# A change to a kernel

A Trainium2 kernel in Tile for eight cores. Each change is traced through the code before it is run; then its result is given, and at the end why.

## The inputs

From the reference program:

~~~python
kernel_name = 'mk_adaln_d1_jaxref_r4_392f64'
~~~

The reference program's inputs, by name, type and shape, before any split over the cores:

~~~text
L0_attn_x: bfloat16 [8, 512, 256]
L0_attn_gamma_h: bfloat16 [256]
L0_attn_wq_h: bfloat16 [256, 512]
L0_attn_wkv_h: bfloat16 [256, 1024]
L0_attn_wo_h: bfloat16 [512, 256]
L0_attn_ln_g: bfloat16 [256]
L0_attn_ln_b: bfloat16 [256]
L0_attn_wqkv_l: bfloat16 [256, 1536]
L0_attn_wo_l: bfloat16 [512, 256]
L0_attn_rt_q: bfloat16 [256]
L0_attn_rt_kv: bfloat16 [256]
L0_ffn_W_fc: bfloat16 [1024, 256]
L0_ffn_W_proj: bfloat16 [256, 1024]
L0_c: bfloat16 [8, 256]
L0_wmod: bfloat16 [256, 1536]
~~~

## The kernel

This version passes the check below.

~~~python
import contextlib
import ml_dtypes
import numpy as np
import concourse.bass as bass
import concourse.tile as tile
from concourse import mybir
from concourse.replica_groups import get_cc_xor_peer_info
F32 = mybir.dt.float32
BF = mybir.dt.bfloat16
ACT = mybir.ActivationFunctionType
ALU = mybir.AluOpType
AX = mybir.AxisListType
NT, D, H, DH, INNER, NSEL, FF = 512, 256, 8, 64, 512, 256, 1024
NB = NT // 128
EPS = 1e-5
BETA, THRESHOLD, STEPS = 0.9, 1.0, 5
NEG = -1e30
TIE = -1e-37
def input_shard_spec():
    ax = ("core_a", "core_b", "hbm")
    return {"L0_attn_x": (ax, None, None), "L0_c": (ax, None), "L0_ffn_W_fc": (ax, None), "L0_ffn_W_proj": (None, ax)}
def _spike_count(y):
    mem, n = 0.0, 0
    for _ in range(STEPS):
        mem = BETA * mem + y - (1.0 if mem > THRESHOLD else 0.0) * THRESHOLD
        n += mem > THRESHOLD
    return n
def _spike_thresholds():
    out = []
    for k in range(1, STEPS + 1):
        lo, hi = 0.0, 2.0 * THRESHOLD
        for _ in range(100):
            mid = 0.5 * (lo + hi)
            lo, hi = (mid, hi) if _spike_count(mid) < k else (lo, mid)
        out.append(lo)
    return out
C_ID, C_IOTA, C_TIE, C_NM, C_SEL = 0, 128, 384, 1280, 1792
C_END = C_SEL + 4 * 5 * 128
def _constants():
    c = np.zeros((128, C_END), np.float32)
    p = np.arange(128)
    c[:, C_ID : C_ID + 128] = np.eye(128)
    c[:, C_IOTA : C_IOTA + 256] = np.arange(256)[None]
    c[:, C_TIE : C_TIE + 896] = np.where(np.arange(896)[None] > p[:, None] + 384, TIE, 0.0)
    nm = c[:, C_NM : C_NM + 512].reshape(128, 4, 2, 64)
    for b in range(NB):
        if b + 1 < NB:
            nm[64:, b, :, 4 + b + 1] = 1.0
        if b >= 1:
            nm[:64, b, :, 8 + b - 1] = 1.0
    sel = c[:, C_SEL : C_SEL + 2560].reshape(2, 64, 4, 5, 128)
    for j in range(4):
        sel[:, 4 + j, :, j, 64:] = NEG
        sel[:, 8 + j, :, j, :64] = NEG
    for i in range(4):
        sel[:, i, i] = 1.0
    return c.astype(ml_dtypes.bfloat16)
def kernel(tc, ins, outs):
    nc = tc.nc
    out = outs[0]
    g = {k.removeprefix("L0_").removeprefix("attn_"): v for k, v in ins.items()}
    const_d = nc.inline_tensor(_constants(), name="own_consts")
    pe, dve, act, pool = nc.tensor, nc.vector, nc.scalar, nc.gpsimd
    with tc.sbuf_pool(name="w", bufs=1) as W, tc.psum_pool(name="ps", bufs=8) as PS:
        def sb(shape, dt, name):
            return W.tile(shape, dt, name=name)
        def bank(dt=F32, shape=(128, 512)):
            return PS.tile(list(shape), dt, name="ps", tag="ps")
        load = nc.sync.dma_start
        cT = sb([128, 2], BF, "cT")
        x = sb([128, NB, D], BF, "x")
        wmod = sb([128, 2, 6 * D], BF, "wmod")
        params = sb([128, 3, 2], BF, "params")
        rtc = sb([128, 2, 2], BF, "rtc")
        cst = sb([128, C_SEL], BF, "cst")
        wsh = sb([128, 2, D], BF, "wsh")
        wqkv = sb([128, 2, 3 * INNER], BF, "wqkv")
        wkvh = sb([128, 2, 2 * INNER], BF, "wkvh")
        wqh = sb([128, 2, INNER], BF, "wqh")
        wol = sb([128, 4, D], BF, "wol")
        woh = sb([128, 4, D], BF, "woh")
        xv = g["x"][0].rearrange("(n p) d -> p n d", p=128)
        wmv = g["wmod"].rearrange("(k p) n -> p k n", p=128)
        wqv = g["wqkv_l"].rearrange("(k p) n -> p k n", p=128)
        with nc.allow_non_contiguous_dma("256 two-byte elements"):
            load(cT[:], g["c"][0].rearrange("(k p) -> p k", p=128))
        load(cst[:, 0:128], const_d[:, 0:128])
        for hf in range(2):
            act.dma_start(x[:, 2 * hf : 2 * hf + 2], xv[:, 2 * hf : 2 * hf + 2])
        act.preload_act_table_set("natural_log_exp_and_others")
        load(wmod[:, :, : 2 * D], wmv[:, :, : 2 * D])
        with nc.allow_non_contiguous_dma("512 two-byte elements"):
            for i, n in enumerate(("rt_q", "rt_kv")):
                load(rtc[:, i, :], g[n].rearrange("(k p) -> p k", p=128))
        load(wsh[:, 0, :], g["ffn_W_fc"][:, :])
        load(wsh[:, 1, :].rearrange("p (k f) -> p k f", k=2), g["ffn_W_proj"].rearrange("(k p) f -> p k f", p=128))
        with nc.allow_non_contiguous_dma("768 two-byte elements"):
            for i, n in enumerate(("gamma_h", "ln_g", "ln_b")):
                load(params[:, i, :], g[n].rearrange("(k p) -> p k", p=128))
        load(cst[:, 128:], const_d[:, 128:C_SEL])
        load(wqkv[:, :, : 2 * INNER], wqv[:, :, : 2 * INNER])
        load(wmod[:, :, 2 * D :], wmv[:, :, 2 * D :])
        load(wkvh[:], g["wkv_h"].rearrange("(k p) n -> p k n", p=128))
        load(wqh[:], g["wq_h"].rearrange("(k p) n -> p k n", p=128))
        load(wqkv[:, :, 2 * INNER :], wqv[:, :, 2 * INNER :])
        sel = sb([128, 4, 5, 128], BF, "sel")
        load(sel[:], const_d[:, C_SEL:].rearrange("p (i j m) -> p i j m", i=4, j=5))
        load(wol[:], g["wo_l"].rearrange("(k p) n -> p k n", p=128))
        load(woh[:], g["wo_h"].rearrange("(k p) n -> p k n", p=128))
        idb = cst[:, C_ID : C_ID + 128]
        iota = cst[:, C_IOTA : C_IOTA + 256]
        nm = cst[:, C_NM : C_NM + 512].rearrange("p (b r c) -> p b r c", b=4, r=2)
        eps = sb([128, 1], F32, "eps")
        pool.memset(eps[:], EPS)
        zero = sb([128, 1], F32, "zero")
        pool.memset(zero[:], 0.0)
        ones = sb([128, 128], BF, "ones")
        pool.memset(ones[:], 1.0)
        def rsqrt(dst, src, bias, n):
            t = sb([128, n], F32, dst.tensor.name + "_ln")
            act.activation(t[:], src, ACT.Ln, bias=bias, scale=1.0)
            act.activation(dst, t[:], ACT.Exp, bias=zero[:], scale=-0.5)
        idf = sb([128, 128], F32, "idf")
        sg = sb([128, 2], F32, "sg")
        sgh = sb([128, 2], BF, "sgh")
        xT = sb([128, 2, NT], BF, "xT")
        st1 = sb([128, NB, 6], F32, "st1")
        mv1 = sb([128, NB, 2], F32, "mv1")
        r1 = sb([128, NB], F32, "r1")
        nv = sb([128, NB], F32, "nv")
        nm1 = sb([128, NB], F32, "nm1")
        nu = sb([128, NB], F32, "nu")
        sca = sb([128, 2, D], F32, "sca")
        wf = sb([128, 2, 2], F32, "wf")
        wd = sb([128, 2, 2, 2], F32, "wd")
        wp = sb([128, 3, 2, 2], BF, "wp")
        wsum = sb([128, 2], F32, "wsum")
        wgT = sb([128, 8, 4, 128], BF, "wgT")
        wmy = sb([128, 4, 128], BF, "wmy")
        par = sb([128, 6], F32, "par")
        S = sb([128, 2, NB], F32, "S")
        h = sb([128, NB, D], F32, "h")
        t1 = sb([128, NB, D], F32, "t1")
        sq = sb([128, D], F32, "sq")
        hs = sb([128, NB], F32, "hs")
        hss = sb([128, NB], F32, "hss")
        ms = sb([128, 2, NB], F32, "ms")
        rr = sb([128, 2, NB], F32, "rr")
        nmr = sb([128, NB], F32, "nmr")
        xl = sb([128, NB, D], BF, "xl")
        hr = sb([128, NB, D], BF, "hr")
        xlT = sb([128, 2, NT], BF, "xlT")
        v = sb([128, NB, H, DH + 1], BF, "v")
        hv = sb([128, 2, H, DH + 1], BF, "hv")
        nmh = sb([128, 2, 2, 64], BF, "nmh")
        PT = [sb([128, 4, 2, 384], BF, f"PT{j}") for j in range(NB)]
        every = sb([128, 8, NB, D], BF, "every")
        SR = {}
        def transpose_x(hf):
            ps = bank(BF)
            for k in range(2):
                for i in range(2):
                    pe.transpose(ps[:, (2 * k + i) * 128 : (2 * k + i + 1) * 128], x[:, 2 * hf + i, k * 128 : (k + 1) * 128], idb)
            act.copy(xT[:, :, hf * 256 : (hf + 1) * 256], ps[:].rearrange("p (k n) -> p k n", k=2))
        def mod_row(n):
            m1 = bank(F32, (128, D))
            for k in range(2):
                pe.matmul(m1[:], sgh[:, k : k + 1].to_broadcast([128, 128]), wmod[:, k, n * D : (n + 1) * D], start=k == 0, stop=k == 1)
            act.activation(sca[:, n, :], m1[:], ACT.Copy, bias=float(n))
        def center(b):
            dve.scalar_tensor_tensor(t1[:, b, :], x[:, b, :], mv1[:, b, 0:1], sca[:, 1, :], ALU.subtract, ALU.mult)
        def make_h(b):
            dve.scalar_tensor_tensor(h[:, b, :], t1[:, b, :], r1[:, b : b + 1], sca[:, 0, :], ALU.mult, ALU.add, accum_out=hs[:, b : b + 1])
            act.activation(sq[:], h[:, b, :], ACT.Square, accum_out=hss[:, b : b + 1])
        def warm_pe(n):
            ps = bank()
            for _ in range(n):
                pe.matmul(ps[:], ones[:], wmod[:, 0, 0:512], start=True, stop=True)
        P = [sb([128, NB, NSEL], BF, f"P{r}") for r in range(2)]
        after = sb([128, 2, NB, NT], BF, "after")
        negb = sb([128, NB], BF, "negb")
        for b in range(1, NB):
            pool.memset(negb[:, b : b + 1], -float(b))
        rank = sb([128, 2, NB], F32, "rank")
        def count(r, b):
            u = C_TIE + 384
            dve.scalar_tensor_tensor(after[:, r, b, 128 * b :], SR[r][:, 128 * b :], S[:, r, b : b + 1], cst[:, u : u + NT - 128 * b], ALU.subtract, ALU.is_gt, accum_out=rank[:, r, b : b + 1])
        def count_earlier(r):
            ps = bank(F32, (128, NB))
            for b in range(1, NB):
                for a in range(b):
                    pe.matmul(ps[:, b : b + 1], after[:, r, a, b * 128 : (b + 1) * 128], ones[:, 0:1], start=a == 0, stop=False)
                pe.matmul(ps[:, b : b + 1], ones[:], negb[:, b : b + 1], start=False, stop=True)
            return ps
        def place(r, b, ps=None):
            if b == 0:
                (pool if r == 0 else dve).tensor_scalar(P[r][:, 0, :], iota, rank[:, r, 0:1], None, ALU.is_equal)
            else:
                dve.tensor_scalar(P[r][:, b, :], iota, ps[:, b : b + 1], rank[:, r, b : b + 1], ALU.add, ALU.is_equal)
        def clear(j, side):
            lo, hi = ((0, 128 if j == 0 else 64), (256 if j == NB - 1 else 320, 384))[side]
            pool.memset(PT[j][:, :, :, lo:hi], 0.0)
        col = sb([128, 8], F32, "col")
        gab = sb([128, 2, 2], F32, "gab")
        sgn = sb([128, 2, 2], F32, "sgn")
        ga = sb([128, D], F32, "ga")
        dgb = sb([128, 2, 128], BF, "dgb")
        gbrow = sb([128, D], BF, "gbrow")
        def cond2_mm():
            pcol = bank(F32, (128, 8))
            for n in range(8):
                c0 = 2 * D + n * 128
                for k in range(2):
                    pe.matmul(pcol[:, n : n + 1], wmod[:, k, c0 : c0 + 128], sgh[:, k : k + 1], start=k == 0, stop=k == 1)
            return pcol
        def cond2(pcol):
            act.copy(col[:], pcol[:])
            pool.tensor_scalar(col[:, 4:6], col[:, 4:6], 1.0, None, ALU.add)
            gates = col[:].rearrange("p (a k) -> p a k", a=4)[:, 0::3, :]
            act.activation(gab[:], gates, ACT.Abs)
            pool.tensor_scalar(sgn[:], gates, 0.0, None, ALU.is_ge)
            pool.tensor_scalar(sgn[:], sgn[:], 2.0, -1.0, ALU.mult, ALU.add)
            pool.tensor_scalar(gab[:], gab[:], 0.25, None, ALU.max)
            pool.tensor_tensor(gab[:], gab[:], sgn[:], ALU.mult)
        def head():
            pool.memset(v[:, :, :, DH : DH + 1], 1.0)
            pool.memset(hv[:, :, :, DH : DH + 1], 1.0)
            pool.memset(nmh[:], 0.0)
            clear(0, 0)
            pool.tensor_copy(idf[:], idb)
            clear(0, 1)
            clear(1, 0)
            clear(1, 1)
            act.activation(sg[:], cT[:], ACT.Exp, bias=zero[:], scale=-1.0)
            transpose_x(0)
            for b in range(2):
                dve.bn_stats(st1[:, b, :], x[:, b, :])
            dve.tensor_scalar(sg[:], sg[:], 1.0, None, ALU.add)
            dve.reciprocal(sg[:], sg[:])
            dve.tensor_tensor(sgh[:], sg[:], cT[:], ALU.mult)
            for b in range(2, 4):
                dve.bn_stats(st1[:, b, :], x[:, b, :])
            for b in range(4):
                dve.bn_aggr(mv1[:, b, :], st1[:, b, :])
            pca = bank(F32, (128, 2))
            for k in range(2):
                for kk in range(2):
                    pe.matmul(pca[:, k : k + 1], wmod[:, kk, D + k * 128 : D + (k + 1) * 128], sgh[:, kk : kk + 1], start=kk == 0, stop=kk == 1)
            for r in range(2):
                dve.scalar_tensor_tensor(wf[:, r, :], pca[:], 1.0, rtc[:, r, :], ALU.add, ALU.mult)
            dve.tensor_scalar(nm1[:], mv1[:, :, 0], -1.0, None, ALU.mult)
            mod_row(1)
            rsqrt(r1[:], mv1[:, :, 1], eps[:], NB)
            mod_row(0)
            for b in (2, 3):
                act.activation(t1[:, b, :], x[:, b, :], ACT.Identity, bias=nm1[:, b : b + 1])
            transpose_x(1)
            pool.tensor_copy(wp[:, 0], wf[:])
            pool.tensor_tensor(wd[:, 0], wf[:], wp[:, 0], ALU.subtract)
            pool.tensor_copy(wp[:, 1], wd[:, 0])
            pool.tensor_tensor(wd[:, 1], wd[:, 0], wp[:, 1], ALU.subtract)
            pool.tensor_copy(wp[:, 2], wd[:, 1])
            for b in (2, 3):
                pool.tensor_tensor(t1[:, b, :], t1[:, b, :], sca[:, 1, :], ALU.mult)
            dve.tensor_scalar(nv[:], mv1[:, :, 1], -0.5, -0.5 * EPS, ALU.mult, ALU.add)
            center(0)
            dve.tensor_tensor(nu[:], r1[:], r1[:], ALU.mult)
            dve.tensor_tensor(nu[:], nu[:], nv[:], ALU.mult)
            center(1)
            dve.scalar_tensor_tensor(r1[:], nu[:], 1.5, r1[:], ALU.add, ALU.mult)
            make_h(0)
            make_h(1)
            psc = bank(F32, (128, NB + 1, 2))
            for b in (0, 1, NB, 2, 3):
                for k in range(2):
                    for n in range(3):
                        pe.matmul(psc[:, b, :], ones[:] if b == NB else xT[:, k, b * 128 : (b + 1) * 128], wp[:, n, :, k], start=(k, n) == (0, 0), stop=(k, n) == (1, 2))
            warm_pe(4)
            make_h(2)
            dve.tensor_copy(wsum[:], psc[:, NB, :])
            dve.tensor_tensor(S[:], mv1[:, :, 0].unsqueeze(1).to_broadcast([128, 2, NB]), wsum[:].unsqueeze(2).to_broadcast([128, 2, NB]), ALU.mult)
            dve.tensor_tensor(S[:], psc[:, 0:NB, :].rearrange("p b r -> p r b"), S[:], ALU.subtract)
            make_h(3)
            dve.tensor_tensor(S[:], S[:], r1[:].unsqueeze(1).to_broadcast([128, 2, NB]), ALU.mult)
            for r in (1, 0):
                SR[r] = bank()
                for b in range(NB):
                    pe.transpose(SR[r][:, b * 128 : (b + 1) * 128], S[:, r, b : b + 1].to_broadcast([128, 128]), idf[:])
            dve.tensor_tensor(ms[:, 0, :], hs[:], hs[:], ALU.mult)
            dve.scalar_tensor_tensor(ms[:, 0, :], hss[:], float(D), ms[:, 0, :], ALU.mult, ALU.subtract)
            dve.tensor_scalar(ms[:, 1, :], hss[:], float(D), 1e-24 * D, ALU.mult, ALU.max)
            dve.tensor_scalar(ms[:, 0, :], ms[:, 0, :], 0.0, EPS * D * D, ALU.max, ALU.add)
            act.activation(rr[:], ms[:], ACT.Ln, bias=zero[:], scale=1.0 / D**2)
            act.activation(rr[:], rr[:], ACT.Exp, bias=zero[:], scale=-0.5)
            dve.scalar_tensor_tensor(nmr[:], hs[:], -1.0 / D, rr[:, 0, :], ALU.mult, ALU.mult)
            for b in range(NB):
                if b % 2:
                    act.activation(xl[:, b, :], h[:, b, :], ACT.Identity, bias=nmr[:, b : b + 1], scale=rr[:, 0, b : b + 1])
                else:
                    dve.tensor_scalar(xl[:, b, :], h[:, b, :], rr[:, 0, b : b + 1], nmr[:, b : b + 1], ALU.mult, ALU.add)
            clear(2, 0)
            clear(2, 1)
            clear(3, 0)
            clear(3, 1)
            pool.tensor_copy(par[:], params[:].rearrange("p a k -> p (a k)"))
            for b in range(NB):
                pool.tensor_scalar(hr[:, b, :], h[:, b, :], rr[:, 1, b : b + 1], None, ALU.mult)
            pt = [[bank(BF, (128, 256)) for _ in range(2)] for _ in range(2)]
            for b in range(NB):
                for k in range(2):
                    pe.transpose(pt[b // 2][k][:, (b % 2) * 128 : (b % 2 + 1) * 128], xl[:, b, k * 128 : (k + 1) * 128], idb)
            pw = bank(BF)
            for i in range(4):
                pe.transpose(pw[:, i * 128 : (i + 1) * 128], wsh[:, i // 2, (i % 2) * 128 : (i % 2) * 128 + 128], idb)
            pcol = cond2_mm()
            for hf in range(2):
                t = slice(hf * 256, hf * 256 + 256)
                act.activation(xlT[:, 0, t], pt[hf][0][:], ACT.Identity, bias=par[:, 4:5], scale=par[:, 2:3])
                dve.tensor_scalar(xlT[:, 1, t], pt[hf][1][:], par[:, 3:4], par[:, 5:6], ALU.mult, ALU.add)
            for b in range(NB):
                count(1, b)
            place(1, 0)
            cond2(pcol)
            act.copy(wmy[:], pw[:].rearrange("p (i n) -> p i n", i=4))
            ninc = cc.remote_dma_broadcast_einops(wgT[:].rearrange("p r i n -> p r (i n)"), wmy[:].rearrange("p i n -> p (i n)"), remote_sem=cc.sems[0], repeat="R p f -> S p R f")
            cc.wait_inc(cc.sems[0], ninc, acquire=[wgT[:]])
        everyone = (mybir.EngineType.PE, mybir.EngineType.DVE, mybir.EngineType.Activation, mybir.EngineType.Pool)
        with tc.collective(replica_groups=[list(range(8))], shared_outs=[wgT[:]], sems=1) as cc:
            with tc.manual_schedule(engines=set(everyone)):
                head()
        qT = sb([128, 4, NT], BF, "qT")
        kT = sb([128, 4, NT], BF, "kT")
        def light_qk(i, halves=1):
            ps = [bank() for _ in range(2)]
            for hf in range(halves):
                t = slice(hf * NT // halves, (hf + 1) * NT // halves)
                for p, c0 in zip(ps, (0, INNER)):
                    for k in range(2):
                        pe.matmul(p[:, t], wqkv[:, k, c0 + i * 128 : c0 + (i + 1) * 128], xlT[:, k, t], start=k == 0, stop=k == 1)
            for p, dst in zip(ps, (qT, kT)):
                act.copy(dst[:, i, :], p[:])
        def light_v_mm(b):
            ps = bank()
            for k in range(2):
                pe.matmul(ps[:], xlT[:, k, b * 128 : (b + 1) * 128], wqkv[:, k, 2 * INNER :], start=k == 0, stop=k == 1)
            return ps
        def light_v_copy(b, ps):
            (act.copy if b < 1 else dve.tensor_copy)(v[:, b, :, 0:DH], ps[:].rearrange("p (h d) -> p h d", h=H))
        def light_v(b):
            light_v_copy(b, light_v_mm(b))
        rT = {}
        def gather(r):
            t = sb([128, 2, NSEL], BF, f"rT{r}")
            ps = bank()
            for k in range(2):
                for b in range(NB):
                    pe.matmul(ps[:, k * 256 : (k + 1) * 256], hr[:, b, k * 128 : (k + 1) * 128], P[r][:, b, :], start=b == 0, stop=b == NB - 1)
            for k in range(2):
                act.activation(t[:, k, :], ps[:, k * 256 : (k + 1) * 256], ACT.Copy, scale=par[:, k : k + 1])
            rT[r] = t
        PqT = sb([128, 2, NT], BF, "PqT")
        def scatter_matrix(*rbs):
            for rb in rbs:
                ps = bank(BF)
                for b in range(NB):
                    pe.transpose(ps[:, b * 128 : (b + 1) * 128], P[0][:, b, rb * 128 : (rb + 1) * 128], idb)
                dve.tensor_copy(PqT[:, rb, :], ps[:])
        hqT = sb([128, 4, NSEL], BF, "hqT")
        hkT = sb([128, 4, NSEL], BF, "hkT")
        def heavy_proj(dst, wt, r, parts=(0, 1)):
            for i in [2 * p for p in parts]:
                ps = bank()
                for ii in range(2):
                    c0 = (i + ii) * 128
                    for k in range(2):
                        pe.matmul(ps[:, ii * 256 : (ii + 1) * 256], wt[:, k, c0 : c0 + 128], rT[r][:, k, :], start=k == 0, stop=k == 1)
                act.copy(dst[:, i : i + 2, :], ps[:].rearrange("p (i n) -> p i n", i=2))
        def heavy_v_mm(b):
            ps = bank()
            for k in range(2):
                pe.matmul(ps[:], rT[1][:, k, b * 128 : (b + 1) * 128], wkvh[:, k, INNER:], start=k == 0, stop=k == 1)
            return ps
        def heavy_v_copy(b, ps):
            (dve.tensor_copy if b else act.copy)(hv[:, b, :, 0:DH], ps[:].rearrange("p (h d) -> p h d", h=H))
        def cond3():
            pga = bank(F32, (128, D))
            for k in range(2):
                pe.transpose(pga[:, k * 128 : (k + 1) * 128], gab[:, 0, k : k + 1].to_broadcast([128, 128]), idf[:])
            act.copy(ga[:], pga[:])
            for k in range(2):
                pool.tensor_scalar(dgb[:, k, :], idb, gab[:, 1, k : k + 1], 1.0 / STEPS, ALU.mult, ALU.mult)
            for w in (woh, wol):
                pool.tensor_tensor(w[:], w[:], ga[:].unsqueeze(1).to_broadcast([128, 4, D]), ALU.mult)
        def cond4():
            pgb = bank(F32, (128, D))
            pe.matmul(pgb[:], ones[:], dgb[:].rearrange("p k n -> p (k n)"), start=True, stop=True)
            act.copy(gbrow[:], pgb[:])
        hp = lambda r: slice(r * 64, r * 64 + 64)
        def st_pair():
            return [bank(F32, (128, 2, 256)) for _ in range(2)]
        def recip(o):
            rec = W.tile([128, 4], F32, name="rec", tag="rec", bufs=4)
            dve.reciprocal(rec[:], o[:, :, DH])
            return rec
        def finish(o, dst, rec=None):
            rec = rec or recip(o)
            dve.tensor_tensor(dst.rearrange("p (h d) -> p h d", h=4), o[:, :, 0:DH], rec[:].unsqueeze(2).to_broadcast([128, 4, DH]), ALU.mult)
        aug = sb([128, NT], BF, "aug")
        osb = sb([128, NB, INNER], BF, "osb")
        oT = sb([128, NB, 4, 128], BF, "oT")
        def light_max(j, gg):
            st = st_pair()
            for ii in range(2):
                i = gg * 2 + ii
                for w in (2 * j, 2 * j + 1):
                    k0, k1 = max(w - 1, 0), min(w + 2, 8)
                    n = (k1 - k0) * 64
                    for r in range(2):
                        o = st[r][(w % 2) * 64 : (w % 2) * 64 + 64, ii, :]
                        q = qT[hp(r), i, w * 64 : w * 64 + 64]
                        pe.matmul(o[:, 0:n], q, kT[hp(r), i, k0 * 64 : k1 * 64], start=True, stop=True)
                        if n < 192:
                            pe.matmul(o[:, n:192], q, kT[hp(r), i, w * 64 : w * 64 + 64], start=True, stop=True)
            for r in range(2):
                dve.tensor_reduce(nm[:, j, r, gg * 2 : gg * 2 + 2], st[r][:, :, 0:192], AX.X, ALU.max, negate=True)
        def light_aug(j):
            ps = bank(BF, (128, 128))
            pe.transpose(ps[:], nm[:, j].rearrange("p r c -> p (r c)"), idb)
            act.copy(aug[:, j * 128 : (j + 1) * 128], ps[:])
        def light_exp(j, gg):
            q0, q1 = max(128 * j - 64, 0), min(128 * j + 192, NT)
            o0 = 64 + q0 - (128 * j - 64)
            n = q1 - q0
            st = st_pair()
            for ii in range(2):
                i = gg * 2 + ii
                for r in range(2):
                    pe.matmul(st[r][:, ii, 0:n], kT[hp(r), i, j * 128 : (j + 1) * 128], qT[hp(r), i, q0:q1], start=True, stop=False)
                for r in range(2):
                    pe.matmul(st[r][:, ii, 0:n], sel[hp(r), i, j, :], aug[hp(r), q0:q1], start=False, stop=True)
            for r in range(2):
                act.activation(PT[j][:, gg * 2 : gg * 2 + 2, r, o0 : o0 + n], st[r][:, :, 0:n], ACT.Exp, bias=zero[:], scale=DH**-0.5)
        def light_out_mm(j, gg):
            o = bank(F32, (128, 4, DH + 1))
            for hh in range(4):
                hd = gg * 4 + hh
                src = [jj for jj in (j - 1, j, j + 1) if 0 <= jj < NB]
                for n, jj in enumerate(src):
                    c0 = 128 + (j - jj) * 128
                    pe.matmul(o[:, hh, :], PT[jj][:, hd // 2, hd % 2, c0 : c0 + 128], v[:, jj, hd, :], start=n == 0, stop=n == len(src) - 1)
            return o, osb[:, j, gg * 256 : (gg + 1) * 256]
        def light_out(j):
            for gg in range(2):
                finish(*light_out_mm(j, gg))
        def light_outT_mm(j):
            ps = bank(BF)
            for i in range(4):
                pe.transpose(ps[:, i * 128 : (i + 1) * 128], osb[:, j, i * 128 : (i + 1) * 128], idb)
            return ps
        def light_outT_copy(j, ps):
            (act.copy if j in (1, 2) else dve.tensor_copy)(oT[:, j], ps[:].rearrange("p (i n) -> p i n", i=4))
        def light_outT(j):
            light_outT_copy(j, light_outT_mm(j))
        augh = sb([128, NSEL], BF, "augh")
        PTh = [sb([128, 4, 2, NSEL], BF, f"PTh{j}") for j in range(2)]
        hosb = sb([128, 2, INNER], BF, "hosb")
        hoT = sb([128, 2, 4, 128], BF, "hoT")
        ho = sb([128, 2, D], BF, "ho")
        def heavy_max(j, gg):
            st = st_pair()
            for ii in range(2):
                for r in range(2):
                    pe.matmul(st[r][:, ii, :], hqT[hp(r), gg * 2 + ii, j * 128 : (j + 1) * 128], hkT[hp(r), gg * 2 + ii, :], start=True, stop=True)
            for r in range(2):
                dve.tensor_reduce(nmh[:, j, r, gg * 2 : gg * 2 + 2], st[r][:], AX.X, ALU.max, negate=True)
        def heavy_aug(j):
            ps = bank(BF, (128, 128))
            pe.transpose(ps[:], nmh[:, j].rearrange("p r c -> p (r c)"), idb)
            dve.tensor_copy(augh[:, j * 128 : (j + 1) * 128], ps[:])
        def heavy_exp(j, gg):
            st = st_pair()
            for ii in range(2):
                i = gg * 2 + ii
                for r in range(2):
                    pe.matmul(st[r][:, ii, :], hkT[hp(r), i, j * 128 : (j + 1) * 128], hqT[hp(r), i, :], start=True, stop=False)
                for r in range(2):
                    pe.matmul(st[r][:, ii, :], sel[hp(r), i, 4, :], augh[hp(r), :], start=False, stop=True)
            for r in range(2):
                act.activation(PTh[j][:, gg * 2 : gg * 2 + 2, r, :], st[r][:], ACT.Exp, bias=zero[:], scale=DH**-0.5)
        def heavy_out(j):
            for gg in range(2):
                o = bank(F32, (128, 4, DH + 1))
                for hh in range(4):
                    hd = gg * 4 + hh
                    for n in range(2):
                        pe.matmul(o[:, hh, :], PTh[n][:, hd // 2, hd % 2, j * 128 : (j + 1) * 128], hv[:, n, hd, :], start=n == 0, stop=n == 1)
                finish(o, hosb[:, j, gg * 256 : (gg + 1) * 256])
        def heavy_outT(j):
            ps = bank(BF)
            for i in range(4):
                pe.transpose(ps[:, i * 128 : (i + 1) * 128], hosb[:, j, i * 128 : (i + 1) * 128], idb)
            dve.tensor_copy(hoT[:, j], ps[:].rearrange("p (i n) -> p i n", i=4))
        def heavy_wo(j):
            ps = bank()
            for i in range(4):
                pe.matmul(ps[:, 0:D], hoT[:, j, i, :], woh[:, i, :], start=i == 0, stop=i == 3)
            act.copy(ho[:, j, :], ps[:, 0:D])
        def middle():
            light_qk(0, halves=2)
            early = count_earlier(1)
            for b in range(1, NB):
                place(1, b, early)
            light_qk(1)
            gather(1)
            light_max(0, 0)
            for b in range(NB):
                count(0, b)
            place(0, 0)
            light_qk(2)
            light_max(1, 0)
            light_qk(3)
            early = count_earlier(0)
            for b in range(1, NB):
                place(0, b, early)
            light_max(2, 0)
            heavy_proj(hkT, wkvh, 1, [0])
            light_max(3, 0)
            gather(0)
            light_max(0, 1)
            heavy_proj(hkT, wkvh, 1, [1])
            light_max(1, 1)
            heavy_proj(hqT, wqh, 0, [0])
            light_max(2, 1)
            heavy_proj(hqT, wqh, 0, [1])
            light_aug(0)
            light_aug(1)
            heavy_max(0, 0)
            light_max(3, 1)
            light_exp(0, 0)
            heavy_max(0, 1)
            light_v(0)
            heavy_v_copy(0, heavy_v_mm(0))
            light_aug(2)
            light_aug(3)
            light_exp(0, 1)
            heavy_max(1, 0)
            light_exp(1, 0)
            heavy_max(1, 1)
            light_exp(1, 1)
            light_exp(2, 0)
            heavy_aug(0)
            cond3()
            heavy_aug(1)
            light_v(1)
            heavy_v_copy(1, heavy_v_mm(1))
            heavy_exp(0, 0)
            heavy_exp(0, 1)
            light_v(2)
            scatter_matrix(0)
            light_out(0)
            heavy_exp(1, 0)
            heavy_exp(1, 1)
            light_v(3)
            scatter_matrix(1)
            light_outT(0)
            light_exp(2, 1)
            light_exp(3, 0)
            heavy_out(0)
            heavy_out(1)
            light_exp(3, 1)
            lo = [light_out_mm(1, gg) for gg in range(2)]
            heavy_outT(0)
            heavy_outT(1)
            for o in lo:
                finish(*o)
            attn_light(0)
            heavy_wo(0)
            heavy_wo(1)
            light_outT(1)
            cond4()
            attn_heavy(0)
            ln2(0)
            light_out(2)
            attn_light(1)
            attn_heavy(1)
            ln2(1)
        hn = sb([128, NB, D], BF, "hn")
        h2T = sb([128, 2, NT], BF, "h2T")
        z = sb([128, NB, 8, 128], BF, "z")
        zr = sb([128, NB, 8, 128], BF, "zr")
        yb = sb([128, NB, D], BF, "yb")
        ind = sb([128, NB, STEPS, D], BF, "ind")
        mine = every[:, 0]
        th = _spike_thresholds()
        X2 = {}
        x2s = sb([128, NB, D], F32, "x2s")
        def attn_light(b):
            X2[b] = x2 = bank(F32, (128, D))
            late = b == 3
            if not late:
                pe.matmul(x2[:], idb, x[:, b, :], start=True, stop=False)
            for i in range(4):
                pe.matmul(x2[:], oT[:, b, i, :], wol[:, i, :], start=late and i == 0, stop=False)
        def attn_heavy(b):
            for rb in range(2):
                pe.matmul(X2[b][:], PqT[:, rb, b * 128 : (b + 1) * 128], ho[:, rb, :], start=False, stop=rb == 1)
        st3 = sb([128, NB, 6], F32, "st3")
        mv3 = sb([128, NB, 2], F32, "mv3")
        ln3 = sb([128, NB], F32, "ln3")
        r3 = sb([128, NB], F32, "r3")
        def ln2(b):
            if b == 3:
                dve.tensor_tensor(x2s[:, b, :], X2[b][:], x[:, b, :], ALU.add)
            dve.bn_stats(st3[:, b, :], x2s[:, b, :] if b == 3 else X2[b][:])
            dve.bn_aggr(mv3[:, b, :], st3[:, b, :])
            bs = slice(b, b + 1)
            if not (b == 3):
                act.copy(x2s[:, b, :], X2[b][:])
            act.activation(ln3[:, bs], mv3[:, b, 1:2], ACT.Ln, bias=eps[:], scale=1.0)
            act.activation(r3[:, bs], ln3[:, bs], ACT.Exp, bias=zero[:], scale=-0.5)
            dve.tensor_scalar(hn[:, b, :], x2s[:, b, :], mv3[:, b, 0:1], r3[:, bs], ALU.subtract, ALU.mult)
        tok = lambda b: slice(b * 128, (b + 1) * 128)
        def ln2_T(b):
            ps = [bank(BF, (128, 128)) for _ in range(2)]
            for k in range(2):
                pe.transpose(ps[k][:], hn[:, b, k * 128 : (k + 1) * 128], idb)
            for k in range(2):
                if (b, k) == (3, 1):
                    act.activation(h2T[:, k, tok(b)], ps[k][:], ACT.Identity, bias=col[:, 2 + k : 3 + k], scale=col[:, 4 + k : 5 + k])
                else:
                    dve.tensor_scalar(h2T[:, k, tok(b)], ps[k][:], col[:, 4 + k : 5 + k], col[:, 2 + k : 3 + k], ALU.mult, ALU.add)
        def ffn1(b, halves=(0, 1)):
            for gg in halves:
                ps = bank(F32, (128, 4, 128))
                for ff in range(4):
                    for k in range(2):
                        pe.matmul(ps[:, ff, :], wgT[:, 4 * gg + ff, k, :], h2T[:, k, tok(b)], start=k == 0, stop=k == 1)
                f = slice(4 * gg, 4 * gg + 4)
                act.activation(zr[:, b, f, :], ps[:], ACT.Relu)
                if (b, gg) == (2, 0):
                    act.activation(z[:, b, f, :], zr[:, b, f, :], ACT.Square)
                else:
                    (pool if b < 2 and gg == 1 else dve).tensor_tensor(z[:, b, f, :], zr[:, b, f, :], zr[:, b, f, :], ALU.mult)
        half = lambda k: slice(k * 128, (k + 1) * 128)
        def ffn2(b, ks=(0, 1)):
            ps = bank(F32, (128, D))
            if b == 0:
                for f in range(8):
                    pe.matmul(ps[:], z[:, b, f, :], wgT[:, f, 2:4, :].rearrange("p k n -> p (k n)"), start=f == 0, stop=f == 7)
            else:
                for k in ks:
                    for f in range(8):
                        pe.matmul(ps[:, half(k)], wgT[:, f, 2 + k, :], z[:, b, f, :], start=f == 0, stop=f == 7)
            c = slice(ks[0] * 128, (ks[-1] + 1) * 128)
            act.copy(yb[:, b, c], ps[:, c])
        def compare(b, ks=(0, 1)):
            c = slice(ks[0] * 128, (ks[-1] + 1) * 128)
            for i, thr in enumerate(th):
                dve.tensor_scalar(ind[:, b, i, c], yb[:, b, c], thr, None, ALU.is_gt)
        def count_spikes(b):
            compare(b)
            dve.tensor_tensor(ind[:, b, 0:2], ind[:, b, 0:2], ind[:, b, 2:4], ALU.add)
            dve.tensor_tensor(ind[:, b, 0], ind[:, b, 0], ind[:, b, 1], ALU.add)
            dve.tensor_tensor(ind[:, b, 0], ind[:, b, 0], ind[:, b, 4], ALU.add)
            pool.tensor_tensor(ind[:, b, 0], ind[:, b, 0], gbrow[:], ALU.mult)
            pool.tensor_tensor(mine[:, b, :], ind[:, b, 0], x2s[:, b], ALU.add)
        def spikes(b, ks=(0, 1)):
            ps = [bank(F32, (128, 128)) for _ in ks]
            for m in range(STEPS):
                for p, k in zip(ps, ks):
                    pe.matmul(p[:], ind[:, b, m, half(k)], dgb[:, k, :], start=m == 0, stop=m == STEPS - 1)
            for p, k in zip(ps, ks):
                dve.tensor_tensor(mine[:, b, half(k)], p[:], x2s[:, b, half(k)], ALU.add)
        def end():
            light_outT(2)
            ln2_T(0)
            light_out(3)
            attn_light(2)
            attn_heavy(2)
            ln2(2)
            ffn1(0, [0])
            light_outT(3)
            ffn1(0, [1])
            ln2_T(1)
            attn_light(3)
            attn_heavy(3)
            ln2(3)
            ffn1(1)
            ln2_T(2)
            ffn2(0)
            ffn1(2, [0])
            ln2_T(3)
            count_spikes(0)
            ffn1(2, [1])
            ffn2(1)
            ship(0)
            ffn1(3)
            compare(1)
            ffn2(2, [0])
            spikes(1)
            ship(1)
            ffn2(2, [1])
            compare(2, [0])
            ffn2(3, [0])
            compare(2, [1])
            spikes(2, [0])
            compare(3, [0])
            ffn2(3, [1])
            spikes(2, [1])
            ship(2)
            compare(3, [1])
            spikes(3, [0])
            spikes(3, [1])
            ship(3)
        pieces = ((0, 1), (1, 1), (2, 1), (3, 1))
        with tc.collective(replica_groups=[list(range(8))], shared_outs=[every[:, 1:]], sems=len(pieces) + 1) as cc:
            def ship(p):
                bl = slice(pieces[p][0], sum(pieces[p]))
                ov = out.rearrange("r (n p) d -> p r n d", p=128)
                if p == len(pieces) - 1:
                    act.dma_start(ov[:, 0, bl], mine[:, bl])
                for arm in tc.SwitchCoreId([mybir.EngineType.Pool, mybir.EngineType.SP]):
                    rank = arm.logical % 8
                    peer = lambda r: get_cc_xor_peer_info(arm.logical - rank + r, r, node_id_4=arm.node_id_4)
                    if rank == 0:
                        if p < len(pieces) - 1:
                            load(ov[:, 0, bl], mine[:, bl])
                        if p == 0:
                            cc.wait_entry_barrier(synchronizes=[every[:, 1:]])
                        cc.wait_inc(cc.sems[p], sum(peer(r).peer_dma_mask.bit_count() for r in range(1, 8)), acquire=[every[:, 1:, bl, :]])
                        for b in range(bl.start, bl.stop):
                            load(ov[:, 1:, b], every[:, 1:, b])
                    else:
                        to = peer(rank)
                        cc.remote_dma(
                            every[:, rank, bl, :],
                            mine[:, bl, :],
                            remote_sem=cc.sems[p],
                            pid=to.peer_pid,
                            routing_id=to.peer_routing_id,
                            dma_engine_mask=to.peer_dma_mask,
                            local_sem=cc.sems[-1],
                        )
                        if p == len(pieces) - 1:
                            cc.wait_inc(cc.sems[-1], len(pieces) * to.peer_dma_mask.bit_count(), acquire_for_writing=[mine], block_collective=True)
            with tc.manual_schedule(engines={mybir.EngineType.PE, mybir.EngineType.SP}):
                middle()
                end()
~~~

## The check

Each version is built for the chip and then run in the instruction-level simulator with its race detector on. The run must end, and the outputs must be finite and agree with the reference within bounds. A version can fail by a data race, a semaphore race, a deadlock, NaN or inf, wrong values, a read of memory that it has not written, or a refusal by the build. The simulator fills memory that was never written with NaN and refuses most reads of bytes that still belong to an earlier tile. Tile gives a tile its slot at its first write; tiles of one tag take their slots in the order in which the code first writes them, while other ready work may be reordered; a deadlock over slots is found when the kernel is built.

## Change 1, to the kernel above

~~~diff
--- before.py
+++ after.py
@@ -185,6 +185,16 @@
         def count(r, b):
             u = C_TIE + 384
             dve.scalar_tensor_tensor(after[:, r, b, 128 * b :], SR[r][:, 128 * b :], S[:, r, b : b + 1], cst[:, u : u + NT - 128 * b], ALU.subtract, ALU.is_gt, accum_out=rank[:, r, b : b + 1])
+        ahead = sb([128, 2, 256], F32, "ahead")
+        junk = sb([128, 256], BF, "junk")
+        negS = sb([128, NB], F32, "negS")
+        def count_off_dve(r, b):
+            w = NT - 128 * b
+            u = C_TIE + 384
+            d = ahead[:, b % 2, 0:w]
+            act.activation(d, SR[r][:, 128 * b :], ACT.Identity, bias=negS[:, b : b + 1])
+            pool.tensor_tensor(after[:, r, b, 128 * b :], d, cst[:, u : u + w], ALU.is_gt)
+            act.activation(junk[:, 0:w], after[:, r, b, 128 * b :], ACT.Copy, accum_out=rank[:, r, b : b + 1])
         def count_earlier(r):
             ps = bank(F32, (128, NB))
             for b in range(1, NB):
@@ -507,16 +517,17 @@
             act.copy(ho[:, j, :], ps[:, 0:D])
         def middle():
             light_qk(0, halves=2)
+            light_qk(1)
             early = count_earlier(1)
             for b in range(1, NB):
                 place(1, b, early)
-            light_qk(1)
+            light_qk(2)
             gather(1)
             light_max(0, 0)
+            pool.tensor_scalar(negS[:], S[:, 0, :], -1.0, None, ALU.mult)
             for b in range(NB):
-                count(0, b)
+                (count if b < 2 else count_off_dve)(0, b)
             place(0, 0)
-            light_qk(2)
             light_max(1, 0)
             light_qk(3)
             early = count_earlier(0)
~~~

### Trace

1. The hunks in order.
   - Hunk 1a adds SBUF tiles `ahead` [128,2,256] F32, `junk` [128,256] BF and `negS` [128,4] F32.
   - Hunk 1b adds `count_off_dve(r, b)`: ACT reads PSUM `SR[r]` into `ahead`, Pool compares into `after`, ACT sums into `rank`.
   - Hunk 2a moves `light_qk(1)` ahead of `count_earlier(1)`, and `light_qk(2)` ahead of `gather(1)`; these use tag `ps`.
   - Hunk 2b adds a Pool write of `negS` from `S[:, 0, :]`.
   - Hunk 2c sends b=2,3 of the r=0 count to the new routine; b=0,1 stay on DVE.

2. Space. The large tiles per partition, in bytes, come in groups.
   - Weights, x, cst and sel: 2048+6144+3584+1024+6144+4096+2048+2048+2048+5120 = 34304.
   - From ones to xlT: 256+512+2048+2048+8192+1024+4096+4096+1024+2048+2048+2048 = 29440.
   - v, hv, nmh, PT and every: 4160+2080+512+24576+16384 = 47712.
   - P, after, ga, dgb, gbrow, qT/kT, rT, PqT, hqT and hkT: 30720.
   - aug to ho: 23040. hn to x2s: 36864.

   The sum is 202080, and the small tiles at 32 to 128 bytes add about 1.5 KiB. The change adds 2048+512+32 = 2592, giving about 206 KB. The Trainium skill's SBUF page gives about 208 KiB usable, which is 212992. The total stays more than 6 KB under that, so it fits.

3. Shapes. At b=2, w=256: `SR[r][:, 256:]` is 256 wide, `ahead[:, 0, 0:256]` matches, `cst[:, 512:768]` lies inside 1792 columns, and `after[:, 0, 2, 256:]` is 256 wide. At b=3, w=128: `SR[r][:, 384:]`, `ahead[:, 1, 0:128]` and `cst[:, 512:640]` agree. `junk[:, 0:w]` fits both. No index leaves its tile.

4. Is the arithmetic the same as the DVE form? The old line computes `(SR - S) > cst`. The new one computes Identity(SR*1 + negS), with `negS` = S times -1.0, which is exact. An fp32 fused multiply-add with scale 1 rounds once, as does a subtract. On the diagonal SR equals S, because the fp32 transpose of the same column supplies it, so the difference is 0 and `0 > 0` is false in the column equal to p. For later columns `cst` is TIE=-1e-37, a normal bf16 value, so an exact tie gives 0 > -1e-37, true, as before. `ahead` is F32, so no small gap is lost to bf16 rounding. The decision is kept.

5. Does the rank sum survive? `junk` is bf16, but `accum_out=rank[:, r, b : b + 1]` is F32, and the ScalarE table page says the accumulator adds the fp32 results. The inputs are 0 or 1, at most 256 of them, so the sum is exact. Is a stale value added? `hss` gets its Square `accum_out` with no prior memset and holds a plain sum, so the output replaces. Each `rank[:, 0, b]` has one writer.

6. Operand legality. ACT may read PSUM fp32; the bias is a [128,1] F32 column in SBUF. Pool's operands `d`, `cst` and `after` are all SBUF, so the ban on GpSimd touching PSUM is respected. The fp32 with bf16 mix has a form like `pool.tensor_tensor(mine[:, b, :], ind[:, b, 0], x2s[:, b], ALU.add)`. Pool compares appear as `ALU.is_ge` and `ALU.is_equal` in tensor_scalar; whether is_gt in tensor_tensor has a separate limit, the Trainium skill does not say, though it describes that Pool op as an ordinary elementwise loop. Identity and Copy need no particular expensive table; Copy is filler in every set, and Identity already runs in `head()`.

7. Who writes `negS` before the bias read? `pool.tensor_scalar(negS[:], S[:, 0, :], -1.0, None, ALU.mult)` is written before the loop and covers all four columns. `S` has its last write in `head()`, the multiply by r1. Tile tracks the Pool-to-ACT dependency, and ACT is outside the manual set {PE, SP}, so its placement is free but still ordered by data.

8. Can ACT and DVE collide in the bank of `SR[0]`? Both read the one PSUM tile: DVE for b=0,1 and ACT for b=2,3. The hardware raises a collision even for two reads. Tile serializes same-bank pairs from two engines within a tensor, and both accesses go through tile `SR[0]`. The pair `dve.bn_stats(... X2[b][:])` and `act.copy(x2s[:, b, :], X2[b][:])` has the same shape of access. The accesses are ordered.

9. Chain through `after` and `rank`. Pool writes `after[:, 0, 2, 256:]`, then ACT reads it for the sum and PE reads columns 384:512 in `count_earlier(0)` for b=3, a=2. `after[:, 0, 3]` is read only by the ACT sum. `place(0, b, early)` reads `rank[:, 0, b]`, written by DVE for b=0,1 and ACT for b=2,3. Partitions stay aligned, so no Pool core reads another core's rows. The two `ahead` halves are distinct for b=2 and 3; `junk` is reused by ACT writes only and never read.

10. Can the move close a slot cycle? The end of `head()` may hold SR[1], SR[0], four `pt`, `pw` and `pcol`: 8 banks. `light_qk(0)` takes two, freed by xlT reads of `pt`; `light_qk(1)` takes two more, freed the same way. `early` then takes one: SR[1] is freed by `count(1, b)`, `pcol` by `cond2`, `pw` by the `wmy` copy. None of these wait on a middle matmul. `light_qk(2)` takes two, available from those or from the qT/kT copies of qk(0).

11. Next, `gather(1)` waits for `place(1, 1..3)`, which needs `early`, already issued on PE. `light_max(0, 0)` needs two banks, freed by copies or by `place`. SR[0] is held until the ACT read for b=3; that needs only S, negS and SR[0], no later PE instruction. `count_earlier(0)` comes after `light_max(1, 0)` and `light_qk(3)`, whose banks are drained by DVE and ACT. Every release leads back to an earlier PE instruction, so the ring does not lock.

12. Data order of the moved projections. `light_max(j, 0)` uses i=0,1: `light_qk(0)` and `light_qk(1)` precede it. `light_max(j, 1)` uses i=2,3: `light_qk(2)` is earlier and `light_qk(3)` still precedes `light_max(0, 1)`. Each index 0 to 3 is still called once. No semaphore or collective call moves.

13. Weighing. The riskiest new access is the ACT read of `SR[0]` beside DVE's; it is one tracked tile, which closes it, and the exact subtraction in F32 `ahead` keeps ranks identical. A small remainder is the Pool `is_gt` with mixed operands. The forecast is that the version builds, runs and agrees with the reference.

Verdict before the run: it passes the check (chance of passing: 88 in 100).

### Result

The version was refused by the build.

~~~text
AssertionError: tensor_tensor on nc.gpsimd: is_gt with in0 dt.float32, in1 dt.bfloat16 and out dt.bfloat16 has no Pool-engine datapath: with a floating-point out the Pool engine runs only pow, or add, subtract and mult on floating-point inputs (neuron-cc: NCC_IBIR766 "the Pool engine only supports pow/add/subtract/mult for float TensorTensor", or NCC_IXCG966 / NCC_IXCG083 when in0 is a 32- or 64-bit integer); use nc.vector.tensor_tensor
~~~

## Trying a fix

The build refuses a tensor_tensor on nc.gpsimd with is_gt, in0 float32, in1 bfloat16 and out bfloat16. That is the added line `pool.tensor_tensor(after[:, r, b, 128 * b :], d, cst[:, u : u + w], ALU.is_gt)`: `d` is a view of F32 `ahead`, while `cst` and `after` are BF. With a floating-point out, Pool's two-tensor form has only pow, or add, subtract and mult on floating inputs. Step 6 left this limit open. No other printed Pool tensor_tensor compares. A repair must decide SR - S > cst on Pool without a two-tensor comparison. DVE would accept the line, but the change moves this work off DVE. Pool can subtract `cst` in F32, then compare with an immediate through tensor_scalar, the form that `sgn` uses with is_ge.

~~~diff
--- before.py
+++ after.py
@@ -194,5 +194,6 @@
             d = ahead[:, b % 2, 0:w]
             act.activation(d, SR[r][:, 128 * b :], ACT.Identity, bias=negS[:, b : b + 1])
-            pool.tensor_tensor(after[:, r, b, 128 * b :], d, cst[:, u : u + w], ALU.is_gt)
+            pool.tensor_tensor(d, d, cst[:, u : u + w], ALU.subtract)
+            pool.tensor_scalar(after[:, r, b, 128 * b :], d, -0.5 * TIE, None, ALU.is_ge)
             act.activation(junk[:, 0:w], after[:, r, b, 128 * b :], ACT.Copy, accum_out=rank[:, r, b : b + 1])
         def count_earlier(r):
~~~

Subtracting BF from F32 into F32 already runs on Pool for `wd`. An exact tie gives 1e-37 in a later column and 0 elsewhere; the threshold 5e-38 separates them, and real gaps between scores are far larger. The update is in place on the same partitions, so it adds no space and no cross-core read. What remains is the ACT Copy with an accumulator output, and the slot order of the moved projections, both previously unbuilt. Passing is likely. Chance of passing: 87 in 100.

The patched version passed the check.

The run confirms that the refused form was the fault and that the `ALU.subtract` and `ALU.is_ge` pair builds and agrees with the reference; the patched version was not run on a chip. The patch cures the fault. It keeps b=2 and b=3 off DVE, and gives up a single Pool instruction per block for two. Gaps between 0 and 5e-38 above `cst` would now be decided differently, and the check showed no harm from that.

## Why change 1 failed

The deciding rule comes from the message: with a floating-point out, Pool's two-tensor form runs a short list of arithmetic operations, and comparisons are outside it. Before the change the same comparison sat inside `dve.scalar_tensor_tensor(...)`, on the Vector engine, and every Pool comparison was a `tensor_scalar`, which protected these lines.

On a chip. The build refuses this version, so no program exists and nothing reaches a chip.

The trace in hindsight. Step 6 went wrong. It met the right operation, asked whether is_gt in tensor_tensor has a separate limit, and set the question aside with an appeal to "an ordinary elementwise loop". That assumed that an ALU operation legal in one Pool form is legal in the other.

The precedent it quoted, `pool.tensor_tensor(mine[:, b, :], ind[:, b, 0], x2s[:, b], ALU.add)`, supports mixed dtypes for add only. In the kernel before the change every Pool `tensor_tensor` is mult, add or subtract, while `ALU.is_ge` and `ALU.is_equal` on Pool occur only in `tensor_scalar`. That split marked the new line as unprecedented. It does not by itself prove the limit, which the message states.

Step 13 then named the ACT read of `SR[0]` as the riskiest access and left this one as "A small remainder". The patched version keeps that ACT read for b=2 and b=3 and passes.

Step 3 misplaces the slices of `cst`. `C_TIE` is 384, so `u = C_TIE + 384` is 768, and the slices are `cst[:, 768:1024]` at b=2 and `cst[:, 768:896]` at b=3, not 512:768 and 512:640. Both lie inside the 1792 columns and have the right widths, so its conclusion holds.

To carry over. When a comparison moves from the Vector engine to Pool, check the operation together with the instruction form and dtypes: the message allows a float-output Pool `tensor_tensor` only pow, add, subtract and mult, while this kernel's Pool comparisons pass as `tensor_scalar`.
